# Cross-attention with layer norm and residual, then a quantized gated feed-forward

A Trainium2 kernel in raw Bass, and a series of changes to it. Each change is traced through the code, then its result is given.

The attention part is one `Block` in which every engine walks the same lists of units: `start_units()`, `batch_units(...)` once per batch with a `Fori` for the middle batches, then `END_UNITS`. `pe` makes products and transposes in PSUM, `act` writes the high parts and the exponentials, `dve` the low parts, maxima and norms, `pool` the reciprocal root of the variance and a bias add, and `sp` the DMAs. For each group `t` of four heads, the high part of the queries in `q_part[t % 2][0]` is laid out by head in `q_masked[t % 2]`, zero elsewhere, so that the `max` matmuls yield products per head, whose row maxima `dve` takes. `q_part`, `qstack`, `kstack` and `q_masked` have two buffers chosen by `t % 2`, and semaphore counts computed from batch, group and step order all reuse. Later blocks split the feed-forward weights into high and low parts and run the quantized gated feed-forward tile by tile.

## The inputs

The reference program's inputs, by name, type and shape:

~~~text
x: float32 [16, 224, 512]
ctx_1024: float32 [16, 750, 512]
L0_xattn_Wq: float32 [512, 512]
L0_xattn_bq: float32 [512]
L0_xattn_Wk: float32 [512, 512]
L0_xattn_bk: float32 [512]
L0_xattn_Wv: float32 [512, 512]
L0_xattn_bv: float32 [512]
L0_xattn_Wo: float32 [512, 512]
L0_xattn_bo: float32 [512]
L0_ffn_w_gate: float32 [1408, 512]
L0_ffn_w_up: float32 [1408, 512]
L0_ffn_w_down: float32 [512, 1408]
~~~

## The kernel

This version passes the check below. Parts that the changes do not touch are left out, as marked.

~~~python
import concourse.bass as bass
from concourse import mybir
from contextlib import ExitStack
F32 = mybir.dt.float32
F32R = mybir.dt.float32r
U32 = mybir.dt.uint32
ALU = mybir.AluOpType
ACT = mybir.ActivationFunctionType
AX = mybir.AxisListType
P = 128
D = 512
KC = D // P
DK = 32
HG = P // DK
NG = D // P
SQ = 224
QH = SQ // 2
SK = 750
KT = 6
KW = SK // KT
SKP = (KT - 1) * KW + P + 1
KSPLIT = (0, 376, SK)
SHIFT = 3 * DK
STK = SHIFT + HG
F = 1408
FC = F // P
CH = (0, 512, 1024, F)
BLK = 16
WU = 2 * FC + FC
EPS = 1e-5
PASSES = ((0, 0), (0, 1), (1, 0))
EXP_MASK = 0x7F800000
SIGN_MASK = 0x80000000
KEEP_MASK = 0xFFE00000
TIE = 2.25 - 2.0 ** -22
QSTEPS = 11
def reached(engine, sem, count):
    if not isinstance(count, int) or count > 0:
        engine.wait_ge(sem, count)
FFN_SLOTS = (0, 1, 3)
PLACES = {
    "max": (0.3, 0.31, 1.3, 2.3, 2.31, 3.3, 4.3, 4.31, 5.3, 6.3, 6.31, 7.3, 8.3, 8.31, 9.3, 10.3),
    "shift": (7.4, 11.4), "pv": (5.1, 9.1), "pv_last": 1.1,
    "sum": 8.1, "inverse": (8.2, 8.25), "heads": 8.28, "heads_hi": 9.2, "sum_lo": 10.2,
    "k": (4.8, 5.8), "k_lo": (5.85, 6.85), "q": 6.8, "q_lo": 7.8, "v": (8.8, 10.8, 11.8),
    "out": (2.6, 3.6), "ctx": (0.6, 1.6, 2.6, 3.6), "xt": (2.7, 3.7), "xt_lo": (3.75, 4.75),
    "norm": (5.6, 6.6), "norm2": (8.6, 9.6), "load": 2.6, "load_res": 6.6, "add_bias": 11.9,
    "ffn_quant": (3.5, 4.5, 4.51, 5.5, 6.5, 7.5, 8.5, 9.5, 10.5, 11.5, 11.51), "ffn_store": 11.6,
}
SLOT_PLACES = (
    {
        "max": (0.15, 0.15, 0.74, 1.46, 1.97, 2.82, 3.42, 4.78, 4.89, 5.54, 6.68, 6.73, 7.87, 7.94, 8.54, 9.17),
        "shift": (5.97, 10.64),
        "pv": (6.66, 11.9),
# ... lines 55 to 155 left out
def slot_units(g, first, last):
    at = PLACES | SLOT_PLACES[g]
    placed = [(float(i), ("score", g, i // 4, i % 4)) for i in range(12)]
    def add(where, *units):
        places = where if isinstance(where, tuple) else (where,)
        placed.extend(zip(places, units))
    ahead = not (last and g == NG - 1)
    if ahead:
        add(0.1, ("stack_low", g + 1))
        add(0.12, ("stack", g + 1))
        add(at["max"], *[("max", g + 1, n) for n in range(16)])
        add(at["shift"], *[("shift", g + 1, n) for n in range(2)])
    add(at["pv"], ("pv", g, 0), ("pv", g, 1))
    if not (first and g == 0):
        add(at["pv_last"], ("pv", g - 1, 2))
        add(at["inverse"], ("inverse", g - 1, 0), ("inverse", g - 1, 1))
        add(at["heads"], ("heads", g - 1))
# ... lines 173 to 202 left out
def batch_units(first, last):
    return [u for g in range(NG) for u in slot_units(g, first, last)]
def start_units():
    units = [("load_x", 0), ("load_w", 0), ("load_ctx", 0), ("load_w", 1), ("load_w", 2), ("load_w", 3)]
    units += [("norm", 0, 0), ("norm", 0, 1), ("norm2", 0, 0), ("norm2", 0, 1)]
    units += [("split_w", 0)] + [("ctx", 0, c) for c in range(KC)] + [("split_w", 1), ("need_w", 0)]
    units += [("k", 0, 0), ("xt", 0, 0), ("k_lo", 0, 0), ("xt_lo", 0, 0), ("xt", 0, 1), ("k", 0, 1)]
    units += [("xt_lo", 0, 1), ("need_w", 1), ("k_lo", 0, 1), ("q", 0), ("mask_q", 0), ("q_lo", 0)]
    units += [("stack_low", 0), ("stack", 0), ("split_w", 2)]
    m = [("max", 0, n) for n in range(16)]
    v = [("v", 0, 0, n) for n in range(KT)]
    units += m[0:2] + [("k", 1, 0)] + m[2:4] + [("k", 1, 1)] + m[4:5] + [("k_lo", 1, 0)] + m[5:6]
    units += [("q", 1), ("mask_q", 1), ("k_lo", 1, 1)] + m[6:8] + [("q_lo", 1), ("split_w", 3), ("need_w", 3)]
    units += v[0:1] + m[8:10] + v[1:2] + [("shift", 0, 0)] + m[10:12] + v[2:3] + m[12:14] + v[3:4] + m[14:15]
    return units + v[4:5] + m[15:16] + v[5:6] + [("shift", 0, 1)]
END_UNITS = [("pv", 3, 2), ("inverse", 3, 0), ("inverse", 3, 1), ("heads", 3), ("heads_hi", 3), ("sum_lo", 3), ("out", 0, 0), ("out", 0, 1)]
def attention(nc, ctx, dram, ident, ln_consts, x1, ffn_raw, ffn_quant, batches):
    def sb(name, shape, dt=F32):
        return ctx.enter_context(nc.sbuf_tensor(name, shape, dt))
    def bank(name):
        return ctx.enter_context(nc.psum_tensor(name, [P, 512], F32))
    def sem(name):
        return ctx.enter_context(nc.semaphore(name))
    w_hi_lo = [[sb(f"w{n}_{h}", [P, KC, D], F32R) for h in ("hi", "lo")] for n in ("k", "q", "v", "o")]
    W_K, W_Q, W_V, W_O = range(4)
    kstack = [sb(f"kstack{i}", [STK, HG, SKP], F32R) for i in range(2)]
    ctx_hi = sb("ctx_hi", [P, KC, SKP], F32R)
    ctx_lo = sb("ctx_lo", [P, KC, SKP], F32R)
    ones = sb("ones", [P, DK])
    biases = sb("biases", [P, 3, KC])
    bo_rows = sb("bo_rows", [QH, D])
    ctx_raw = sb("ctx_raw", [P, KC, SK])
    ctx_part = (ctx_hi, ctx_lo)
    qstack = [sb(f"qstack{i}", [STK, HG, SQ], F32R) for i in range(2)]
    k_low = sb("k_low", [P, SK], F32R)
    k_part = [[sb(f"k_high{i}", [P, SK], F32R), k_low] for i in range(2)]
    q_masked = [sb(f"q_masked{i}", [P, HG, SQ], F32R) for i in range(2)]
    q_part = [[sb(f"q_part{i}{h}", [P, SQ], F32R) for h in range(2)] for i in range(2)]
    values_whole = sb("values", [P, 2, KT, 256])
    values = values_whole[0:KW, :, :, :]
    probs_whole = sb("probs", [P, 3, HG, 2, SQ])
    probs = [probs_whole[0:KW, p, :, :, :] for p in range(3)]
    in_values = values_whole[:, :, :, :].rearrange("p a b c -> p (a b c)")
# ... lines 246 to 284 left out
    x_loaded = sem("x_loaded")
    res_loaded = sem("res_loaded")
    x1_stored = sem("x1_stored")
    stacked = [sem(f"stacked{i}") for i in range(2)]
    low_stacked = sem("low_stacked")
    neg_zeroed = sem("neg_max_zeroed")
    mask_zeroed = sem("q_mask_zeroed")
    masked = [sem(f"q_masked{i}") for i in range(2)]
    fw_loaded = sem("fw_share_loaded")
    small_loaded = sem("small_loaded")
    w_loaded = [sem(f"w_loaded{n}") for n in range(4)]
    w_hi_done = sem("w_hi_done")
    w_lo_done = sem("w_lo_done")
    consts_made = sem("consts_made")
    ident_made = sem("ident_made")
    pads_zeroed = sem("pads_zeroed")
    ones_stacked = sem("ones_stacked")
    fw_steps = sem("fw_quant_steps")
    fw_stored = sem("fw_share_stored")
    STACK_DMAS = 5 * HG
    def index_of(unit, b):
        kind = unit[0]
        if kind == "v":
            return ((b + unit[1]) * 2 + unit[2]) * KT + unit[3]
        per = {"score": 12, "max": 16, "shift": 2, "k": 2, "q": 1, "pv": 3, "sum": 1}
        if kind in per:
            place = unit[2] * 4 + unit[3] if kind == "score" else unit[2] if len(unit) > 2 else 0
            return (b * NG + unit[1]) * per[kind] + place
        return (b + unit[1]) * {"xt": 2, "out": 2, "ctx": KC}[kind] + unit[2]
    def count(b, *unit):
        return index_of(unit, b) + 1
    def stack_count(b, t):
        return (b * (NG // 2) + t // 2 + 1) * 16 * STACK_DMAS
    def mask_count(b, t):
        return (b * (NG // 2) + t // 2 + 1) * 16 * HG
    def low_count(b, t):
        return (b * NG + t + 1) * 16 * HG
    def freed(engine, unit, b):
        kind = unit[0]
        done = {"k": lo_done["k"], "q": lo_done["q"], "xt": lo_done["xt"], "v": v_copied, "out": x1_done,
                "max": max_reduced, "shift": shift_copied}[kind]
        reached(engine, done, count(b, *unit))
    def phases(engine, body):
        body(0, start_units(), [None, None], [None, None])
        v_end = [("v", 0, 0, KT - 2), ("v", 0, 0, KT - 1)]
        m_end = [("max", 0, 15), ("shift", 0, 1)]
        body(0, batch_units(True, False), list(v_end), list(m_end))
        with engine.Fori(1, batches - 1) as b:
            body(b, batch_units(False, False), list(v_end), list(m_end))
        v_last = [("v", 0, 1, KT - 2), ("v", 0, 1, KT - 1)]
        body(batches - 1, batch_units(False, True), list(v_end), list(m_end))
        body(batches - 1, END_UNITS, v_last, [None, None])
    block = ctx.enter_context(nc.Block())
    @block.tensor
    def _(pe):
        def body(b, units, proj_last, max_last):
            proj = mx = 0
            for u in units:
# ... lines 343 to 355 left out
                if kind == "k":
# ... lines 357 to 361 left out
                    for c in range(KC):
                        for ws, cs in PASSES:
                            last = nc.tensor.matmul(out[:, 0:hi - lo], w_hi_lo[W_K][ws][:, c, g * P:(g + 1) * P],
                                                    ctx_part[cs][:, c, lo:hi], start=(n == 0), stop=(n == 11))
                            n += 1
                    last.then_inc(made["k"], 1)
                elif kind == "q":
                    g = t % NG
# ... lines 370 to 372 left out
                    for c in range(KC):
                        for ws, cs in PASSES:
                            last = nc.tensor.matmul(out[:, 0:SQ], w_hi_lo[W_Q][ws][:, c, g * P:(g + 1) * P],
                                                    xt_part[cs][:, c, :], start=(n == 0), stop=(n == 11))
                            n += 1
                    last.then_inc(made["q"], 1)
                elif kind == "v":
                    half, kt = u[2], u[3]
                    n = 0
                    for c in range(KC):
                        for cs, ws in PASSES:
# ... lines 384 to 386 left out
                            n += 1
                    last.then_inc(made["v"], 1)
                elif kind == "xt":
                    reached(pe, xn_done, 2 * (b + t) + u[2] + 1)
                    for c in range(KC):
                        last = nc.tensor.transpose(out[:, c * QH:(c + 1) * QH], xn[:, u[2], c * P:(c + 1) * P],
                                                   ident[0:QH, 0:QH])
                    last.then_inc(made["xt"], 1)
                elif kind == "out":
                    reached(pe, lo_done["sum"], count(b, "sum", NG * t + 3))
                    n = 0
                    for g in range(NG):
                        for os_, ws in PASSES:
                            last = nc.tensor.matmul(out[0:QH, :], o_part[os_][:, g, u[2] * QH:(u[2] + 1) * QH],
                                                    w_hi_lo[W_O][ws][:, g, :], start=(n == 0), stop=(n == 11))
                            n += 1
                    last.then_inc(made["out"], 1)
                elif kind == "max":
                    half, j, kh = u[2] // 8, u[2] % 8 // 2, u[2] % 2
                    if u[2] == 0:
                        reached(pe, hi_done["k"], count(b, "k", t, 1))
                        reached(pe, masked[t % 2], mask_count(b, t))
                    lo, hi = KSPLIT[kh], KSPLIT[kh + 1]
                    nc.tensor.matmul(out[0:QH, 0:hi - lo], q_masked[t % 2][:, j, half * QH:(half + 1) * QH],
                                     k_part[t % 2][0][:, lo:hi], start=True, stop=True).then_inc(made["max"], 1)
                elif kind == "shift":
                    reached(pe, max_negated, count(b, "shift", t, u[2]))
                    nc.tensor.transpose(out[:, 0:QH], neg_max[:, u[2], :],
                                        ident[0:QH, 0:QH]).then_inc(made["shift"], 1)
                elif kind == "score":
                    p, j = u[2], u[3]
                    if p == 0 and j == 0:
                        reached(pe, stacked[t % 2], stack_count(b, t))
                        reached(pe, low_stacked, low_count(b, t))
                        reached(pe, shift_copied, count(b, "shift", t, 1))
                    reached(pe, exp_done, count(b, "score", t, p, j) - 2)
                    for k in range(2):
                        kt = 2 * p + k
                        last = nc.tensor.matmul(score_bank[j % 2][:, k * SQ:(k + 1) * SQ],
                                                kstack[t % 2][0:STK, j, kt * KW:kt * KW + P],
                                                qstack[t % 2][:, j, :], start=True, stop=True)
                    last.then_inc(made["score"], 1)
                elif kind == "pv":
                    p = u[2]
                    reached(pe, exp_done, count(b, "score", t, p, HG - 1))
                    if p == 0:
                        reached(pe, normalized, count(b, "sum", t - 2))
                        if t % 2 == 0:
                            reached(pe, v_copied, count(b, "v", 0, t // 2, KT - 1))
                    for k in range(2):
# ... lines 437 to 443 left out
                        for j in range(HG):
                            last = nc.tensor.matmul(pv_bank[t % 2][j * DK:(j + 1) * DK, SQ:2 * SQ], ones[0:KW, :],
                                                    probs[p][:, j, k, :], start=False, stop=(kt == KT - 1),
                                                    skip_group_check=True)
                    last.then_inc(made["pv"], 1)
                elif kind == "need_w":
                    pe.wait_ge(w_lo_done, t + 1)
# ... lines 451 to 456 left out
    def _(act):
        def body(b, units, proj_last, max_last):
            proj = mx = 0
            for u in units:
# ... lines 461 to 467 left out
                if kind == "score":
                    p, j = u[2], u[3]
                    act.wait_ge(made["score"], count(b, *u))
                    if j == 0:
                        reached(act, made["pv"], count(b, "pv", t - 1, p))
                    nc.scalar.activation(probs[p][:, j, :, :], score_bank[j % 2][0:KW, 0:2 * SQ].rearrange(
                        "p (k q) -> p k q", k=2), ACT.Exp, scale=float(DK) ** -0.5).then_inc(exp_done, 1)
                elif kind == "k":
                    lo, hi = KSPLIT[u[2]], KSPLIT[u[2] + 1]
                    act.wait_ge(made["k"], count(b, *u))
                    if u[2] == 0:
                        reached(act, stacked[t % 2], stack_count(b, t - 2))
                        reached(act, made["max"], count(b, "max", t - 2, 15))
                    nc.scalar.activation(k_part[t % 2][0][:, lo:hi], src[:, 0:hi - lo], ACT.Identity,
                                         bias=biases[:, 1, t % NG:t % NG + 1]).then_inc(hi_done["k"], 1)
                elif kind == "q":
                    act.wait_ge(made["q"], count(b, *u))
                    nc.scalar.activation(q_part[t % 2][0][:, :], src[:, 0:SQ], ACT.Identity,
                                         bias=biases[:, 0, t % NG:t % NG + 1]).then_inc(hi_done["q"], 1)
                elif kind == "v":
                    act.wait_ge(made["v"], count(b, *u))
                    if u[3] % 3 == 0:
                        reached(act, made["pv"], count(b, "pv", NG * (t - 1) + 2 * u[2] + 1, 2))
                    nc.scalar.activation(values[:, u[2], u[3], :], src[0:KW, 0:256], ACT.Copy).then_inc(v_copied, 1)
                elif kind == "xt":
                    act.wait_ge(made["xt"], count(b, *u))
                    reached(act, made["q"], count(b, "q", NG * t - 1))
                    nc.scalar.activation(xt_part[0][:, :, u[2] * QH:(u[2] + 1) * QH],
                                         src[:, 0:KC * QH].rearrange("p (c q) -> p c q", c=KC),
                                         ACT.Copy).then_inc(hi_done["xt"], 1)
                elif kind == "ctx":
                    reached(act, ctx_loaded, 16 * (b + t + 1))
                    if u[2] == 0:
                        reached(act, made["k"], count(b, "k", NG * t - 1, 1))
                        reached(act, made["v"], count(b, "v", t - 1, 1, KT - 1))
                    nc.scalar.activation(ctx_hi[:, u[2], 0:SK], ctx_raw[:, u[2], :], ACT.Copy)\
                        .then_inc(hi_done["ctx"], 1)
                elif kind == "shift":
                    act.wait_ge(made["shift"], count(b, *u))
                    row = mbank[SHIFT:STK, 0:QH].unsqueeze(1).to_broadcast([HG, HG, QH])
                    nc.scalar.activation(qstack[t % 2][SHIFT:STK, :, u[2] * QH:(u[2] + 1) * QH], row,
                                         ACT.Copy).then_inc(shift_copied, 1)
                elif kind == "heads_hi":
                    reached(act, normalized, count(b, "sum", t))
                    if t % NG == 0:
                        reached(act, made["out"], count(b, "out", t // NG - 1, 1))
                    nc.scalar.activation(o_part[0][:, t % NG, :], heads[:, :], ACT.Identity,
                                         bias=biases[:, 2, t % NG:t % NG + 1]).then_inc(hi_done["sum"], 1)
                elif kind == "split_w":
                    act.wait_ge(w_loaded[t], 16)
                    nc.scalar.activation(w_hi_lo[t][0][:, :, :], w_raw[t], ACT.Copy)\
# ... lines 519 to 522 left out
        for par in range(2):
            nc.scalar.activation(kstack[par][SHIFT:STK, :, :], ident[SHIFT:STK, SHIFT:STK].unsqueeze(2).to_broadcast(
                [HG, HG, SKP]), ACT.Copy).then_inc(ones_stacked, 1)
        act.wait_ge(small_loaded, 64)
        phases(act, body)
    @block.vector
    def _(dve):
        def body(b, units, proj_last, max_last):
            proj = mx = 0
            where = {}
            for u in units:
# ... lines 534 to 540 left out
                if kind == "max":
                    half, j, kh = u[2] // 8, u[2] % 8 // 2, u[2] % 2
                    dve.wait_ge(made["max"], count(b, *u))
                    nc.vector.tensor_reduce(row_max[:, half, j, kh:kh + 1], mbank[0:QH, 0:KSPLIT[kh + 1] - KSPLIT[kh]],
                                            AX.X, ALU.max).then_inc(max_reduced, 1)
                    if u[2] % 8 == 7:
                        dve.wait_ge(max_reduced, count(b, *u))
# ... lines 548 to 550 left out
                elif kind == "k_lo":
                    k = ("k", t, u[2])
                    lo, hi = KSPLIT[u[2]], KSPLIT[u[2] + 1]
                    dve.wait_ge(hi_done["k"], count(b, *k))
                    if u[2] == 0:
                        reached(dve, stacked[t % 2], stack_count(b, t - 2))
# ... lines 557 to 561 left out
                elif kind == "q_lo":
                    dve.wait_ge(hi_done["q"], count(b, "q", t))
                    nc.vector.scalar_tensor_tensor(q_part[t % 2][1][:, :], where[("q", t)][:, 0:SQ],
                                                   biases[:, 0, t % NG:t % NG + 1],
                                                   q_part[t % 2][0][:, :].bitcast(F32), ALU.add,
                                                   ALU.subtract).then_inc(lo_done["q"], 1)
                elif kind == "xt_lo":
                    k = ("xt", t, u[2])
                    dve.wait_ge(hi_done["xt"], count(b, *k))
                    part = slice(u[2] * QH, (u[2] + 1) * QH)
                    nc.vector.tensor_tensor(xt_part[1][:, :, part],
# ... lines 573 to 575 left out
                elif kind == "ctx":
                    dve.wait_ge(hi_done["ctx"], count(b, *u))
                    nc.vector.tensor_tensor(ctx_lo[:, u[2], 0:SK], ctx_raw[:, u[2], :],
                                            ctx_hi[:, u[2], 0:SK].bitcast(F32), ALU.subtract)\
# ... lines 580 to 585 left out
                elif kind == "heads":
                    dve.wait_ge(inverted, 2 * count(b, "sum", t))
                    nc.vector.tensor_tensor(heads[:, :], pv_bank[t % 2][:, 0:SQ], heads[:, :],
                                            ALU.mult).then_inc(normalized, 1)
                elif kind == "sum_lo":
                    dve.wait_ge(hi_done["sum"], count(b, "sum", t))
                    nc.vector.scalar_tensor_tensor(o_part[1][:, t % NG, :], heads[:, :],
                                                   biases[:, 2, t % NG:t % NG + 1],
# ... lines 594 to 610 left out
                elif kind == "norm2":
                    n = 2 * (b + t) + u[2]
                    dve.wait_ge(pow_steps, 2 * n + 2)
                    nc.vector.tensor_scalar(xn[:, u[2], :], xn[:, u[2], :], mean_var[:, u[2], 0:1],
                                            rstd[:, u[2]:u[2] + 1], ALU.subtract, ALU.mult).then_inc(xn_done, 1)
                elif kind == "out":
                    dve.wait_ge(made["out"], count(b, *u))
                    reached(dve, bias_added, 2 * (b + t) + u[2] + 1)
                    nc.vector.tensor_tensor(res[:, u[2], :], where[u][0:QH, :], res[:, u[2], :],
                                            ALU.add).then_inc(x1_done, 1)
                elif kind == "split_w":
                    dve.wait_ge(w_hi_done, t + 1)
                    nc.vector.tensor_tensor(w_hi_lo[t][1][:, :, :], w_raw[t],
                                            w_hi_lo[t][0][:, :, :].bitcast(F32), ALU.subtract).then_inc(w_lo_done, 1)
        nc.vector.memset(neg_max[:, :, :], 0.0).then_inc(neg_zeroed, 1)
        nc.vector.memset(ones[:, :], 1.0).then_inc(consts_made, 1)
        nc.vector.memset(ln_consts[:, 0:1], -0.5).then_inc(consts_made, 1)
        nc.vector.memset(ln_consts[:, 1:2], EPS).then_inc(consts_made, 1)
        dve.wait_ge(small_loaded, 64)
        dve.wait_ge(neg_zeroed, 1)
        phases(dve, body)
    @block.gpsimd
    def _(pool):
        def body(b, units, proj_last, max_last):
            for u in units:
                kind, t = u[0], u[1]
                if kind == "norm":
                    n = 2 * (b + t) + u[2]
                    pool.wait_ge(var_done, n + 1)
                    nc.gpsimd.tensor_tensor(rstd[:, u[2]:u[2] + 1], mean_var[:, u[2], 1:2], ln_consts[0:QH, 1:2],
                                            ALU.add).then_inc(pow_steps, 1)
                    pool.wait_ge(pow_steps, 2 * n + 1)
                    nc.gpsimd.tensor_tensor(rstd[:, u[2]:u[2] + 1], rstd[:, u[2]:u[2] + 1], ln_consts[0:QH, 0:1],
                                            ALU.pow).then_inc(pow_steps, 1)
                elif kind == "add_bias":
                    reached(pool, res_loaded, 16 * (b + t + 1))
                    for h in range(2):
                        nc.gpsimd.tensor_tensor(res[:, h, :], res[:, h, :], bo_rows[:, :], ALU.add)\
                            .then_inc(bias_added, 1)
        nc.gpsimd.memset(ident[:, :], 0.0).then_inc(ident_made, 1)
        for par in range(2):
            nc.gpsimd.memset(kstack[par][0:SHIFT, :, SK:SKP].bitcast(F32), 0.0).then_inc(pads_zeroed, 1)
        for par in range(2):
            nc.gpsimd.memset(q_masked[par][:, :, :].bitcast(F32), 0.0).then_inc(mask_zeroed, 1)
        for part in ctx_part:
            nc.gpsimd.memset(part[:, :, SK:SKP].bitcast(F32), 0.0).then_inc(pads_zeroed, 1)
        pool.wait_ge(ident_made, 1)
        nc.gpsimd.affine_select(out=ident[:, :], in_=ident[:, :], compare_op=ALU.not_equal, fill=1.0,
                                base=0, pattern=[[-1, P]], channel_multiplier=1).then_inc(ident_made, 1)
        pool.wait_ge(consts_made, 3)
        pool.wait_ge(small_loaded, 64)
        phases(pool, body)
    @block.sync
    def _(sp):
        def share_of(weights, m, b):
            return weights[m].rearrange("r c -> (r c)").rearrange("(p b k) -> b p k", p=P, k=share)[
                bass.ds(b, 1), :, :].rearrange("b p k -> (b p) k")
        heads_of = [slice(j * DK, (j + 1) * DK) for j in range(HG)]
        def rows(tensor, b, h=None):
            view = tensor.rearrange("b (h p) d -> b p h d", h=2)
            if h is None:
                return view[bass.ds(b, 1), :, :, :].rearrange("b p h d -> (b p) h d")
            return view[bass.ds(b, 1), :, h, :].rearrange("b p d -> (b p) d")
        def body(b, units, proj_last, max_last):
            for u in units:
# ... lines 676 to 696 left out
                elif kind == "load_x":
                    reached(sp, made["xt"], 2 * (b + t))
                    sp.dma_start(xn[:, :, :], rows(dram["x"], b + t)).then_inc(x_loaded, 16)
                elif kind == "load_res":
                    reached(sp, x1_stored, 32 * (b + t))
                    sp.dma_start(res[:, :, :], rows(dram["x"], b + t)).then_inc(res_loaded, 16)
                elif kind == "out":
                    reached(sp, x1_done, count(b, *u))
                    sp.dma_start(rows(x1, b + t, u[2]), res[:, u[2], :]).then_inc(x1_stored, 16)
                elif kind == "mask_q":
                    sp.wait_ge(hi_done["q"], count(b, "q", t))
                    reached(sp, made["max"], count(b, "max", t - 2, 15))
                    for j in range(HG):
                        sp.dma_start(q_masked[t % 2][heads_of[j], j, :].bitcast(F32),
                                     q_part[t % 2][0][heads_of[j], :].bitcast(F32)).then_inc(masked[t % 2], 16)
                elif kind == "stack_low":
                    par = t % 2
                    reached(sp, lo_done["q"], count(b, "q", t))
                    reached(sp, made["score"], count(b, "score", t - 2, 2, 3))
                    for j in range(HG):
                        sp.dma_start(kstack[par][2 * DK:3 * DK, j, 0:SK].bitcast(F32), k_low[heads_of[j], :].bitcast(F32))\
                            .then_inc(low_stacked, 16)
                elif kind == "stack":
                    par = t % 2
                    for j in range(HG):
                        for r in range(2):
                            sp.dma_start(kstack[par][heads_of[r], j, 0:SK].bitcast(F32),
                                         k_part[par][0][heads_of[j], :].bitcast(F32)).then_inc(stacked[par], 16)
                        for r, qp in enumerate((0, 1, 0)):
                            sp.dma_start(qstack[par][heads_of[r], j, :].bitcast(F32),
                                         q_part[par][qp][heads_of[j], :].bitcast(F32)).then_inc(stacked[par], 16)
        sp.wait_ge(mask_zeroed, 2)
        phases(sp, body)
        sp.wait_ge(x1_stored, 32 * batches)
        sp.wait_ge(fw_stored, 48 * batches)
def quantize_step(nc, n, x, a, out, work, scales):
    width = x.shape[1]
    nb = width // BLK
    amax, scale, inv = (s[:, 0:nb] for s in scales)
    power, t = (w[:, 0:width] for w in work)
    def blocks(ap):
        return ap.rearrange("p (n k) -> p n k", k=BLK)
    def spread(ap):
        return ap.unsqueeze(2).to_broadcast([P, nb, BLK])
# ... lines 741 to 763 left out
def feed_forward_weights(nc, ctx, ffn_quant, ffn, ident):
    raw = [[ctx.enter_context(nc.sbuf_tensor(f"fw_raw{r}{n}", [P, D], F32)) for n in range(3)] for r in range(2)]
    banks = [ctx.enter_context(nc.psum_tensor(f"fw_bank{n}", [P, D], F32)) for n in range(3)]
    loaded = [[ctx.enter_context(nc.semaphore(f"fw_loaded{r}{n}")) for n in range(3)] for r in range(2)]
    turned = ctx.enter_context(nc.semaphore("fw_turned"))
    hi_done = ctx.enter_context(nc.semaphore("fw_hi_done"))
    lo_done = ctx.enter_context(nc.semaphore("fw_lo_done"))
    block = ctx.enter_context(nc.Block())
    def place(n, part, i):
        if n == 2:
            return ffn[2][part][:, bass.ds(i, 1), :].rearrange("p a (m n) -> p (a m) n", m=KC)
        return ffn[n][part][:, :, bass.ds(i * P, P)]
    def trips(engine, body):
        body(0, 0, 0)
        with engine.Fori(0, FC // 2) as i:
            body(2 * i + 1, 1, i)
            body(2 * i + 2, 0, i + 1)
    @block.sync
    def _(sp):
        views = [ffn_quant[0].rearrange("(i p) k -> i p k", p=P), ffn_quant[1].rearrange("(i p) k -> i p k", p=P),
                 ffn_quant[2].rearrange("(m p) (j k) -> j p m k", p=P, k=P)]
        def body(i, r, earlier):
            for n in range(3):
                reached(sp, turned, 3 * i - 5 + n)
                if n == 2:
                    sp.dma_start(raw[r][2][:, :].rearrange("p (m k) -> p m k", k=P),
                                 views[2][bass.ds(i, 1), :, :, :].rearrange("a p m k -> (a p) m k"))\
                        .then_inc(loaded[r][n], 16)
                else:
                    sp.dma_start(raw[r][n][:, :], views[n][bass.ds(i, 1), :, :].rearrange("a p k -> (a p) k"))\
                        .then_inc(loaded[r][n], 16)
        body(0, 0, 0)
        body(1, 1, 0)
        body(2, 0, 1)
        with sp.Fori(1, FC // 2) as i:
            body(2 * i + 1, 1, i)
            body(2 * i + 2, 0, i + 1)
    @block.tensor
    def _(pe):
        def body(i, r, earlier):
            for n in range(3):
                unit = 3 * i + n
                pe.wait_ge(loaded[r][n], 16 * earlier + 16)
                reached(pe, lo_done, unit - 2)
                for c in range(KC):
                    last = nc.tensor.transpose(banks[n][:, c * P:(c + 1) * P], raw[r][n][:, c * P:(c + 1) * P],
                                               ident[:, :])
                last.then_inc(turned, 1)
        trips(pe, body)
    @block.scalar
    def _(act):
        def body(i, r, earlier):
            for n in range(3):
                act.wait_ge(turned, 3 * i + n + 1)
                nc.scalar.activation(place(n, 0, i), banks[n][:, :].rearrange("p (c k) -> p c k", c=KC),
                                     ACT.Copy).then_inc(hi_done, 1)
        trips(act, body)
    @block.vector
    def _(dve):
        def body(i, r, earlier):
            for n in range(3):
                dve.wait_ge(hi_done, 3 * i + n + 1)
                nc.vector.tensor_tensor(place(n, 1, i), banks[n][:, :].rearrange("p (c k) -> p c k", c=KC),
                                        place(n, 0, i).bitcast(F32), ALU.subtract).then_inc(lo_done, 1)
        trips(dve, body)
def period_units(n, first=None, left=None):
    def has(k):
        return (first is None or first + k >= 0) and (left is None or k < left)
    def quant(*steps):
        return [("quant", n, s, has(-1), has(2)) for s in steps if has(-1) or has(2)]
    def when(k, *units):
        return list(units) if has(k) else []
# ... lines 836 to 845 left out
def ffn_start_units():
    def quant(n):
        return [("quant", n, s, False, True) for s in range(1, QSTEPS + 1)]
    return [("load", 0), ("load", 1), ("norm", 0), ("normalize", 0), *quant(-2), ("turn_x", 0), ("load", 2),
            ("norm", 1), ("normalize", 1), *quant(-1), ("turn_x_lo", 0), ("norm", 2), ("normalize", 2)]
def feed_forward(nc, ctx, x1, out, ffn, ident, ln_consts, tiles):
    def sb(name, shape, dt=F32):
        return ctx.enter_context(nc.sbuf_tensor(name, shape, dt))
    def bank(name):
        return ctx.enter_context(nc.psum_tensor(name, [P, 512], F32))
    def sem(name):
        return ctx.enter_context(nc.semaphore(name))
    W = F + D
# ... lines 859 to 894 left out
    def phases(engine, body):
        body(0, ffn_start_units())
        for n in range(3):
            body(0, period_units(n, first=n))
        with engine.Fori(1, tiles // 2 - 2) as i:
            body(i, period_units(1) + period_units(2))
        for n in range(1, 6):
            body(tiles // 2 - 2, period_units(n, left=4 - n))
        body(tiles // 2 - 2, [("store", 3)])
    def quant_count(tile, step):
        return QSTEPS * tile + step
    def chunk(c):
        return slice(CH[c], CH[c + 1])
    def by_chunk(ap):
        return ap.rearrange("p (m k) -> p m k", k=P)
    block = ctx.enter_context(nc.Block())
    @block.sync
    def _(sp):
        xs = x1.rearrange("b s d -> (b s) d").rearrange("(n p) d -> n p d", p=P)
        ys = out.rearrange("b s d -> (b s) d").rearrange("(n p) d -> n p d", p=P)
        def body(i, units):
            for kind, n, *_rest in units:
                tile = 2 * i + n
                if kind == "load":
                    reached(sp, x_normed, tile - 1)
                    sp.dma_start(xn[n % 2][:, :], xs[bass.ds(tile, 1), :, :].rearrange("a p d -> (a p) d"))\
                        .then_inc(x_loaded[n % 2], 16)
                elif kind == "load_res":
                    reached(sp, stored[n % 2], 16 * (i + n // 2))
                    sp.dma_start(res[n % 2][:, :], xs[bass.ds(tile, 1), :, :].rearrange("a p d -> (a p) d"))\
                        .then_inc(res_loaded[n % 2], 16)
                elif kind == "store":
                    reached(sp, y_done, tile + 1)
                    sp.dma_start(ys[bass.ds(tile, 1), :, :].rearrange("a p d -> (a p) d"), res[n % 2][:, :])\
                        .then_inc(stored[n % 2], 16)
        phases(sp, body)
        for par in range(2):
            sp.wait_ge(stored[par], 16 * (tiles // 2))
    @block.tensor
    def _(pe):
        def body(i, units):
            for kind, n, *rest in units:
                tile = 2 * i + n
                if kind == "turn_x":
                    reached(pe, q_steps, quant_count(tile, QSTEPS))
                    reached(pe, x_lo, tile)
                    reached(pe, h_lo, 3 * (tile - 4) + 2)
                    for c in range(KC):
                        col = F + c * P
                        last = nc.tensor.transpose(turn_bank[0][:, c * P:(c + 1) * P], quantized[:, col:col + P],
                                                   ident[:, :])
                    last.then_inc(x_turned, 1)
                elif kind == "gate_up":
                    c = rest[0]
                    q = 3 * tile + c
                    par = (3 * n + c) % 2
                    w = CH[c + 1] - CH[c]
                    reached(pe, x_lo, tile + 1)
                    reached(pe, hidden_done, q - 1)
                    for m, banks in ((0, gate_bank), (1, up_bank)):
                        k = 0
                        for kc in range(KC):
                            for xs_, ws in PASSES:
                                last = nc.tensor.matmul(banks[par][:, 0:w], xqt[n % 2][xs_][:, kc, :],
                                                        ffn[m][ws][:, kc, chunk(c)], start=(k == 0), stop=(k == 11))
                                k += 1
                    last.then_inc(gated, 1)
                elif kind == "turn_h":
                    c, after_x = rest
                    q = 3 * tile + c
                    reached(pe, q_steps, quant_count(tile + 3, QSTEPS))
                    reached(pe, h_lo, q - 1 if c else q)
                    if c == 1 and after_x:
                        reached(pe, x_lo, tile + 4)
                    for m in range(CH[c] // P, CH[c + 1] // P):
                        col = m * P - CH[c]
                        last = nc.tensor.transpose(turn_bank[1 - c % 2][:, col:col + P],
                                                   quantized[:, m * P:(m + 1) * P], ident[:, :])
                    last.then_inc(h_turned, 1)
                elif kind == "down":
                    c = rest[0]
                    q = 3 * tile + c
                    reached(pe, h_lo, q + 1)
                    if c == 0:
                        reached(pe, y_done, tile)
                    for m in range(CH[c] // P, CH[c + 1] // P):
                        for k, (hs, ws) in enumerate(PASSES):
                            last = nc.tensor.matmul(down_bank[n % 2][:, :], hqt[hs][:, m, :], ffn[2][ws][:, m, :],
                                                    start=(m == 0 and k == 0), stop=(m == FC - 1 and k == 2))
                    last.then_inc(down_part, 1)
        phases(pe, body)
    @block.scalar
    def _(act):
        def body(i, units):
            for kind, n, *rest in units:
                tile = 2 * i + n
                if kind == "turn_x":
                    act.wait_ge(x_turned, tile + 1)
                    nc.scalar.activation(xqt[n % 2][0][:, :, :], by_chunk(turn_bank[0][:, :]),
                                         ACT.Copy).then_inc(x_hi, 1)
                elif kind == "gate_up":
                    c = rest[0]
                    q = 3 * tile + c
                    par = (3 * n + c) % 2
                    w = CH[c + 1] - CH[c]
                    act.wait_ge(gated, q + 1)
                    reached(act, hidden_done, q - 1)
                    nc.scalar.activation(act_gate[par][:, 0:w], gate_bank[par][:, 0:w],
                                         ACT.Silu).then_inc(silu_done, 1)
                elif kind == "turn_h":
                    c = rest[0]
                    q = 3 * tile + c
                    w = CH[c + 1] - CH[c]
                    act.wait_ge(h_turned, q + 1)
                    reached(act, down_part, q - 2)
                    nc.scalar.activation(hqt[0][:, CH[c] // P:CH[c + 1] // P, :],
                                         by_chunk(turn_bank[1 - c % 2][:, 0:w]), ACT.Copy).then_inc(h_hi, 1)
        phases(act, body)
    @block.gpsimd
    def _(pool):
        def body(i, units):
            for kind, n, *_rest in units:
                tile = 2 * i + n
                if kind == "norm":
                    pool.wait_ge(ln_steps, 2 * tile + 2)
                    nc.gpsimd.tensor_tensor(rstd[:, :], mean_var[:, 1:2], ln_consts[:, 1:2],
                                            ALU.add).then_inc(pow_steps, 1)
                    pool.wait_ge(pow_steps, 2 * tile + 1)
                    nc.gpsimd.tensor_tensor(rstd[:, :], rstd[:, :], ln_consts[:, 0:1],
                                            ALU.pow).then_inc(pow_steps, 1)
        phases(pool, body)
    @block.vector
    def _(dve):
        def body(i, units):
            for kind, n, *rest in units:
# ... lines 1030 to 1036 left out
                elif kind == "normalize":
                    dve.wait_ge(pow_steps, 2 * tile + 2)
                    nc.vector.tensor_scalar(hidden[:, F:W], xn[n % 2][:, :], mean_var[:, 0:1], rstd[:, :],
                                            ALU.subtract, ALU.mult).then_inc(x_normed, 1)
                elif kind == "quant":
                    step, with_h, with_x = rest
# ... lines 1043 to 1061 left out
                elif kind == "hidden":
# ... lines 1063 to 1068 left out
                    nc.vector.tensor_tensor(hidden[:, chunk(c)], act_gate[par][:, 0:w], up_bank[par][:, 0:w],
                                            ALU.mult).then_inc(hidden_done, 1)
                elif kind == "turn_h_lo":
                    c = rest[0]
# ... lines 1073 to 1083 left out
def cross_attention_ffn(nc, dram, out):
    batches = dram["x"].shape[0]
    x1 = nc.dram_tensor("x1_scratch", (batches, SQ, D), F32, kind="Internal").ap()
    ffn_raw = [dram[n] for n in ("gate", "up", "down")]
    ffn_quant = [nc.dram_tensor(f"ffn_quant{n}", w.shape, F32, kind="Internal").ap() for n, w in enumerate(ffn_raw)]
    with ExitStack() as whole:
        def keep(name, shape, dt=F32):
            return whole.enter_context(nc.sbuf_tensor(name, shape, dt))
# ... lines 1092 to 1101 left out
def kernel(x, ctx_1024, L0_xattn_Wq, L0_xattn_bq, L0_xattn_Wk, L0_xattn_bk, L0_xattn_Wv, L0_xattn_bv,
# ... lines 1103 to 1108 left out
    def turned(w):
        return np.ascontiguousarray(np.asarray(w).T.reshape(KC, P, D).transpose(1, 0, 2))
    def columns(b):
        return np.ascontiguousarray(np.asarray(b).reshape(KC, P).T)
# ... lines 1113 to 1121 left out
    dram = {n: nc.dram_tensor(f"in_{n}", a.shape, mybir.dt.from_np(a.dtype), kind="ExternalInput").ap()
            for n, a in arrays.items()}
    out = nc.dram_tensor("out_0", x.shape, F32, kind="ExternalOutput").ap()
# ... lines 1125 to 1128 left out
~~~

## The check

Each version is built for the chip and then run in the instruction-level simulator with its race detector on. The run must end, and the outputs must be finite and agree with the reference within bounds. A version can fail by a data race (a PSUM bank conflict among them), a semaphore race, a deadlock, NaN or inf, wrong values, a read of memory that it has not written, or a refusal by the build. The simulator fills memory that was never written with NaN and refuses most reads of bytes that still belong to an earlier tile.

## Change 1, to the kernel above

~~~diff
--- before.py
+++ after.py
@@ -302,6 +302,7 @@
     fw_steps = sem("fw_quant_steps")
     fw_stored = sem("fw_share_stored")
     STACK_DMAS = 5 * HG
+    heads_of = [slice(j * DK, (j + 1) * DK) for j in range(HG)]
     def index_of(unit, b):
         kind = unit[0]
         if kind == "v":
@@ -316,7 +317,7 @@
     def stack_count(b, t):
         return (b * (NG // 2) + t // 2 + 1) * 16 * STACK_DMAS
     def mask_count(b, t):
-        return (b * (NG // 2) + t // 2 + 1) * 16 * HG
+        return (b * (NG // 2) + t // 2 + 1) * HG
     def low_count(b, t):
         return (b * NG + t + 1) * 16 * HG
     def freed(engine, unit, b):
@@ -642,6 +643,14 @@
                     pool.wait_ge(pow_steps, 2 * n + 1)
                     nc.gpsimd.tensor_tensor(rstd[:, u[2]:u[2] + 1], rstd[:, u[2]:u[2] + 1], ln_consts[0:QH, 0:1],
                                             ALU.pow).then_inc(pow_steps, 1)
+                elif kind == "mask_q":
+                    pool.wait_ge(hi_done["q"], count(b, "q", t))
+                    reached(pool, made["max"], count(b, "max", t - 2, 15))
+                    q_hi = q_part[t % 2][0]
+                    nc.gpsimd.tensor_tensor(q_masked[t % 2][heads_of[0], 0, :], q_hi[heads_of[0], :],
+                                            ones[heads_of[0], 0:1].to_broadcast([DK, SQ]), ALU.mult)                        .then_inc(masked[t % 2], 1)
+                    for j in range(1, HG):
+                        nc.gpsimd.tensor_copy(q_masked[t % 2][heads_of[j], j, :], q_hi[heads_of[j], :])                            .then_inc(masked[t % 2], 1)
                 elif kind == "add_bias":
                     reached(pool, res_loaded, 16 * (b + t + 1))
                     for h in range(2):
@@ -659,6 +668,7 @@
                                 base=0, pattern=[[-1, P]], channel_multiplier=1).then_inc(ident_made, 1)
         pool.wait_ge(consts_made, 3)
         pool.wait_ge(small_loaded, 64)
+        pool.wait_ge(mask_zeroed, 2)
         phases(pool, body)
     @block.sync
     def _(sp):
@@ -725,7 +735,6 @@
                         for r, qp in enumerate((0, 1, 0)):
                             sp.dma_start(qstack[par][heads_of[r], j, :].bitcast(F32),
                                          q_part[par][qp][heads_of[j], :].bitcast(F32)).then_inc(stacked[par], 16)
-        sp.wait_ge(mask_zeroed, 2)
         phases(sp, body)
         sp.wait_ge(x1_stored, 32 * batches)
         sp.wait_ge(fw_stored, 48 * batches)
~~~

The change adds a `mask_q` branch on `nc.gpsimd` that writes `q_masked`, scales `mask_count` to `HG` per group, and moves the `mask_zeroed` wait from `sp` to `pool`. Two things are to be checked: whether every write of `q_masked` by any queue is ordered against the others, and whether `masked[t % 2]` reaching `mask_count` means that all writes for that group have landed.

The diff adds a `mask_q` branch to the `pool` body and leaves the one in the `sync` body, with its `sp.dma_start(q_masked[t % 2][heads_of[j], j, :].bitcast(F32),`, as it stands. Both queues walk `start_units()`, so both meet `("mask_q", 0)`. Each waits for `hi_done["q"]` to reach 1. For `t` = 0 the count on `made["max"]` is (0 - 2) * 16 + 15 + 1 = -16, so `reached` emits no wait. One increment by `act` releases both queues, and neither waits on the other. The DMA for head 0 and the `nc.gpsimd.tensor_tensor` then write the same 32 partitions of `q_masked[0]` in no order, which is a data race.

At the second place a group adds 4 * 16 + 4 * 1 = 68 to `masked[0]`, while `mask_count(0, 0)` is 4, so a single DMA meets the wait. That is a second fault. The wait feeds on increments of these same writers, so their clash is met first. Both branches store the same `q_hi` numbers; on a chip the harm would come from the early wait.

Verdict: it fails with a data race.

Result: the version failed with a data race.

~~~text
RaceCondition: Single-core race (core 0)
WRITE(q_masked0) without proper synchronization with prior op WRITE(q_masked0) that updates q_masked0 to 16, but this WRITE only waited on q_masked0 >= 0. The prior op is SDMA packets on HWDGE queue of SP (qSPDynamicHW) engines 0,1,2,3,4,5,6,7,8,9,10,11,12,13,14,15 (#10 on engine 0).
Prior Instruction I-5461 :  SP DMACopy wait:S[q_hi_done]>=1 out=[dt.float32@q_masked0_set:[[896, 32], [1, 224]]] in=[dt.float32@q_part00_set:[[224, 32], [1, 224]]] queue=qSPDynamicHW mode=Copy oob_is_err=True cce_op=AluOpType.bypass single_packet=False ant_dge_precooked=False  update:S[q_masked0]+=16
[cut]
~~~

## Change 2, to the kernel above

~~~diff
--- before.py
+++ after.py
@@ -302,6 +302,7 @@
     fw_steps = sem("fw_quant_steps")
     fw_stored = sem("fw_share_stored")
     STACK_DMAS = 5 * HG
+    heads_of = [slice(j * DK, (j + 1) * DK) for j in range(HG)]
     def index_of(unit, b):
         kind = unit[0]
         if kind == "v":
@@ -316,7 +317,7 @@
     def stack_count(b, t):
         return (b * (NG // 2) + t // 2 + 1) * 16 * STACK_DMAS
     def mask_count(b, t):
-        return (b * (NG // 2) + t // 2 + 1) * 16 * HG
+        return (b * (NG // 2) + t // 2 + 1) * HG
     def low_count(b, t):
         return (b * NG + t + 1) * 16 * HG
     def freed(engine, unit, b):
@@ -659,6 +660,7 @@
                                 base=0, pattern=[[-1, P]], channel_multiplier=1).then_inc(ident_made, 1)
         pool.wait_ge(consts_made, 3)
         pool.wait_ge(small_loaded, 64)
+        pool.wait_ge(mask_zeroed, 2)
         phases(pool, body)
     @block.sync
     def _(sp):
@@ -725,7 +727,6 @@
                         for r, qp in enumerate((0, 1, 0)):
                             sp.dma_start(qstack[par][heads_of[r], j, :].bitcast(F32),
                                          q_part[par][qp][heads_of[j], :].bitcast(F32)).then_inc(stacked[par], 16)
-        sp.wait_ge(mask_zeroed, 2)
         phases(sp, body)
         sp.wait_ge(x1_stored, 32 * batches)
         sp.wait_ge(fw_stored, 48 * batches)
~~~

The change drops the factor 16 from `mask_count`, defines `heads_of` in `attention`, and moves the wait on `mask_zeroed` from the `sp` queue to the `pool` queue. Two things are to be checked: whether the `mask_q` DMAs into `q_masked` start after its memsets have finished, and whether `masked[t % 2]` reaching `mask_count` means that all `HG` DMAs have landed.

The `mask_q` DMAs stay on `sp` behind `sp.wait_ge(hi_done["q"], count(b, "q", t))`. `pool` now waits for `mask_zeroed` to reach 2, the increments of its two memsets, before `phases(pool, body)`, so its `norm` steps follow them. `norm2` waits on `pow_steps`, the `xt` transposes on `xn_done`, and `act` waits on `made["xt"]` ahead of the `q` activation that raises `hi_done["q"]`. The DMAs therefore start after the memsets.

Each group has `HG` = 4 DMAs, each with `.then_inc(masked[t % 2], 16)`, so a full group adds 64. `mask_count(0, 0)` is now (0 + 0 + 1) * 4 = 4, and that is what `pe` awaits before the first `max` matmul. By the DMA page of the Trainium skill the engines of a DMA add 1 each on their own, and only the full count shows that the data landed. The value 4 is met by one DMA while three heads may still be in flight, yet the matmuls read `q_masked[0][:, j, ...]` for all four. For `t` = 2 the count is 8, which group 0's 64 already exceeds. The wait is a semaphore race.

Verdict: it fails with a semaphore race.

Result: the version failed with a semaphore race.

~~~text
SemaphoreRace: PE (I-111) waits for semaphore $141 q_masked0 >= 4, which can be met by SP (I-5361) (incremented it to 16) and also by SP (I-5364) (incremented it to 64): on hardware the wait may pass after either.
~~~

## Change 3, to the kernel above

~~~diff
--- before.py
+++ after.py
@@ -725,7 +725,6 @@
                         for r, qp in enumerate((0, 1, 0)):
                             sp.dma_start(qstack[par][heads_of[r], j, :].bitcast(F32),
                                          q_part[par][qp][heads_of[j], :].bitcast(F32)).then_inc(stacked[par], 16)
-        sp.wait_ge(mask_zeroed, 2)
         phases(sp, body)
         sp.wait_ge(x1_stored, 32 * batches)
         sp.wait_ge(fw_stored, 48 * batches)
~~~

The change removes the wait on `mask_zeroed` that the `sp` queue makes before `phases(sp, body)`. Two things are to be checked: whether the waits that remain order the first `mask_q` DMAs into `q_masked` after the memsets of it on `pool`, and whether the `max` matmuls read the zeroed rows of `q_masked` only after those memsets have finished.

On `pool` the memsets of `q_masked` stand ahead of `phases(pool, body)`, hence ahead of the first `norm`. The TensorE page of the Trainium skill makes each Q7 core a strict FIFO, and the GPSIMD page completes an instruction only when all eight cores are done. So the `pow` that brings `pow_steps` to 2 completes after both memsets. `norm2` does `dve.wait_ge(pow_steps, 2 * n + 2)` and raises `xn_done`; the `xt` transposes wait for `xn_done`; `act` does `act.wait_ge(made["xt"], count(b, *u))` for `("xt", 0, 0)` and `("xt", 0, 1)` ahead of `("q", 0)` in its queue. That activation raises `hi_done["q"]` to 1, which the first `mask_q` awaits. `("mask_q", 1)` awaits 2, later in the same chain.

The `max` matmuls of group 0 wait for `masked[0]` to reach `mask_count(0, 0)` = 1 * 16 * 4 = 64. Four DMAs of 16 give exactly 64, and each was issued behind that chain. `masked[1]` works alike for group 1. The zeroed rows and the copied heads are in place before any read.

Verdict: it passes the check.

Result: the version passed the check.

## Change 4, to the kernel above

~~~diff
--- before.py
+++ after.py
@@ -302,6 +302,7 @@
     fw_steps = sem("fw_quant_steps")
     fw_stored = sem("fw_share_stored")
     STACK_DMAS = 5 * HG
+    heads_of = [slice(j * DK, (j + 1) * DK) for j in range(HG)]
     def index_of(unit, b):
         kind = unit[0]
         if kind == "v":
@@ -316,7 +317,7 @@
     def stack_count(b, t):
         return (b * (NG // 2) + t // 2 + 1) * 16 * STACK_DMAS
     def mask_count(b, t):
-        return (b * (NG // 2) + t // 2 + 1) * 16 * HG
+        return (b * (NG // 2) + t // 2 + 1) * HG
     def low_count(b, t):
         return (b * NG + t + 1) * 16 * HG
     def freed(engine, unit, b):
@@ -659,13 +660,13 @@
                                 base=0, pattern=[[-1, P]], channel_multiplier=1).then_inc(ident_made, 1)
         pool.wait_ge(consts_made, 3)
         pool.wait_ge(small_loaded, 64)
+        pool.wait_ge(mask_zeroed, 2)
         phases(pool, body)
     @block.sync
     def _(sp):
         def share_of(weights, m, b):
             return weights[m].rearrange("r c -> (r c)").rearrange("(p b k) -> b p k", p=P, k=share)[
                 bass.ds(b, 1), :, :].rearrange("b p k -> (b p) k")
-        heads_of = [slice(j * DK, (j + 1) * DK) for j in range(HG)]
         def rows(tensor, b, h=None):
             view = tensor.rearrange("b (h p) d -> b p h d", h=2)
             if h is None:
~~~

The change drops the factor 16 from `mask_count`, moves the definition of `heads_of` from the `sync` block to `attention`, and adds a wait on `mask_zeroed` to `pool`. Two things are to be checked: whether the `sync` body still resolves `heads_of` to the same slices, and whether `masked[t % 2]` reaching `mask_count` means that all `mask_q` DMAs of the group have landed.

`heads_of` is now built in `attention` by the same expression, `[slice(j * DK, (j + 1) * DK) for j in range(HG)]`, with the same `DK` = 32 and `HG` = 4. The `sync` function is nested in `attention` and no longer binds the name, so its `body` finds the enclosing list: 0:32, 32:64, 64:96 and 96:128. The DMAs keep their rows, and `sp` keeps its own wait on `mask_zeroed`.

The `mask_q` branch on `sp` still issues four DMAs per group, each ending `.then_inc(masked[t % 2], 16)`, so a complete group adds 4 * 16 = 64. `mask_count(0, 0)` has become (0 + 0 + 1) * 4 = 4. Before `("max", 0, 0)` the line `reached(pe, masked[t % 2], mask_count(b, t))` thus waits for 4. Any of the four DMAs carries the semaphore past 4, and the DMA page of the Trainium skill says that increments arrive engine by engine and that only the full count proves landing. `pe` can pass with one head written and go on to read all four slices of `q_masked[0]`. Which DMA met the wait is not determined: a semaphore race.

Verdict: it fails with a semaphore race.

Result: the version failed with a semaphore race.

~~~text
SemaphoreRace: PE (I-111) waits for semaphore $141 q_masked0 >= 4, which can be met by SP (I-5362) (incremented it to 16) and also by SP (I-5365) (incremented it to 64): on hardware the wait may pass after either.
~~~

## Change 5, on top of change 3

~~~diff
--- before.py
+++ after.py
@@ -229,6 +229,7 @@
     ctx_hi = sb("ctx_hi", [P, KC, SKP], F32R)
     ctx_lo = sb("ctx_lo", [P, KC, SKP], F32R)
     ones = sb("ones", [P, DK])
+    head_mask = sb("head_mask", [P, HG])
     biases = sb("biases", [P, 3, KC])
     bo_rows = sb("bo_rows", [QH, D])
     ctx_raw = sb("ctx_raw", [P, KC, SK])
@@ -288,8 +289,8 @@
     stacked = [sem(f"stacked{i}") for i in range(2)]
     low_stacked = sem("low_stacked")
     neg_zeroed = sem("neg_max_zeroed")
-    mask_zeroed = sem("q_mask_zeroed")
-    masked = [sem(f"q_masked{i}") for i in range(2)]
+    head_mask_made = sem("head_mask_made")
+    masked = sem("q_masked")
     fw_loaded = sem("fw_share_loaded")
     small_loaded = sem("small_loaded")
     w_loaded = [sem(f"w_loaded{n}") for n in range(4)]
@@ -315,8 +316,6 @@
         return index_of(unit, b) + 1
     def stack_count(b, t):
         return (b * (NG // 2) + t // 2 + 1) * 16 * STACK_DMAS
-    def mask_count(b, t):
-        return (b * (NG // 2) + t // 2 + 1) * 16 * HG
     def low_count(b, t):
         return (b * NG + t + 1) * 16 * HG
     def freed(engine, unit, b):
@@ -405,7 +404,7 @@
                     half, j, kh = u[2] // 8, u[2] % 8 // 2, u[2] % 2
                     if u[2] == 0:
                         reached(pe, hi_done["k"], count(b, "k", t, 1))
-                        reached(pe, masked[t % 2], mask_count(b, t))
+                        reached(pe, masked, count(b, "q", t))
                     lo, hi = KSPLIT[kh], KSPLIT[kh + 1]
                     nc.tensor.matmul(out[0:QH, 0:hi - lo], q_masked[t % 2][:, j, half * QH:(half + 1) * QH],
                                      k_part[t % 2][0][:, lo:hi], start=True, stop=True).then_inc(made["max"], 1)
@@ -622,6 +621,10 @@
                     dve.wait_ge(w_hi_done, t + 1)
                     nc.vector.tensor_tensor(w_hi_lo[t][1][:, :, :], w_raw[t],
                                             w_hi_lo[t][0][:, :, :].bitcast(F32), ALU.subtract).then_inc(w_lo_done, 1)
+        nc.vector.memset(head_mask[:, :], 0.0).then_inc(head_mask_made, 1)
+        dve.wait_ge(head_mask_made, 1)
+        for j in range(HG):
+            nc.vector.memset(head_mask[j * DK:(j + 1) * DK, j:j + 1], 1.0).then_inc(head_mask_made, 1)
         nc.vector.memset(neg_max[:, :, :], 0.0).then_inc(neg_zeroed, 1)
         nc.vector.memset(ones[:, :], 1.0).then_inc(consts_made, 1)
         nc.vector.memset(ln_consts[:, 0:1], -0.5).then_inc(consts_made, 1)
@@ -642,6 +645,13 @@
                     pool.wait_ge(pow_steps, 2 * n + 1)
                     nc.gpsimd.tensor_tensor(rstd[:, u[2]:u[2] + 1], rstd[:, u[2]:u[2] + 1], ln_consts[0:QH, 0:1],
                                             ALU.pow).then_inc(pow_steps, 1)
+                elif kind == "mask_q":
+                    pool.wait_ge(hi_done["q"], count(b, "q", t))
+                    reached(pool, made["max"], count(b, "max", t - 2, 15))
+                    nc.gpsimd.tensor_tensor(q_masked[t % 2][:, :, :],
+                                            q_part[t % 2][0][:, :].unsqueeze(1).to_broadcast([P, HG, SQ]),
+                                            head_mask[:, :].unsqueeze(2).to_broadcast([P, HG, SQ]), ALU.mult)\
+                        .then_inc(masked, 1)
                 elif kind == "add_bias":
                     reached(pool, res_loaded, 16 * (b + t + 1))
                     for h in range(2):
@@ -650,8 +660,6 @@
         nc.gpsimd.memset(ident[:, :], 0.0).then_inc(ident_made, 1)
         for par in range(2):
             nc.gpsimd.memset(kstack[par][0:SHIFT, :, SK:SKP].bitcast(F32), 0.0).then_inc(pads_zeroed, 1)
-        for par in range(2):
-            nc.gpsimd.memset(q_masked[par][:, :, :].bitcast(F32), 0.0).then_inc(mask_zeroed, 1)
         for part in ctx_part:
             nc.gpsimd.memset(part[:, :, SK:SKP].bitcast(F32), 0.0).then_inc(pads_zeroed, 1)
         pool.wait_ge(ident_made, 1)
@@ -659,6 +667,7 @@
                                 base=0, pattern=[[-1, P]], channel_multiplier=1).then_inc(ident_made, 1)
         pool.wait_ge(consts_made, 3)
         pool.wait_ge(small_loaded, 64)
+        pool.wait_ge(head_mask_made, 1 + HG)
         phases(pool, body)
     @block.sync
     def _(sp):
@@ -703,12 +712,6 @@
                 elif kind == "out":
                     reached(sp, x1_done, count(b, *u))
                     sp.dma_start(rows(x1, b + t, u[2]), res[:, u[2], :]).then_inc(x1_stored, 16)
-                elif kind == "mask_q":
-                    sp.wait_ge(hi_done["q"], count(b, "q", t))
-                    reached(sp, made["max"], count(b, "max", t - 2, 15))
-                    for j in range(HG):
-                        sp.dma_start(q_masked[t % 2][heads_of[j], j, :].bitcast(F32),
-                                     q_part[t % 2][0][heads_of[j], :].bitcast(F32)).then_inc(masked[t % 2], 16)
                 elif kind == "stack_low":
                     par = t % 2
                     reached(sp, lo_done["q"], count(b, "q", t))
~~~

The change builds `q_masked` with one `nc.gpsimd.tensor_tensor` that multiplies broadcast `q_part` by a new `head_mask`, replacing the memsets and DMAs, and uses one semaphore `masked`. Two things are to be checked: whether `head_mask_made` reaching `1 + HG` means that `head_mask` is complete, and whether `masked` reaching `count(b, "q", t)` means that `q_masked[t % 2]` holds group `t`.

On `dve` the zero memset of `head_mask` adds 1 to `head_mask_made`, `dve.wait_ge(head_mask_made, 1)` holds the queue until it has finished, and four memsets of 1.0 on rows `j * DK:(j + 1) * DK` add 4. The total is 5, so `pool.wait_ge(head_mask_made, 1 + HG)` needs every one of them, and no zero lands over a one.

Each `mask_q` unit issues one `tensor_tensor` over all of `[P, HG, SQ]`, which writes the zero positions too, and adds 1 to `masked`. `count(b, "q", t)` is `b * 4 + t + 1`: 1 for group 0, 2 for group 1. By the skill's TensorE page each Q7 core is a strict FIFO, so these instructions complete in order and that count means group `t` is written. For reuse, `pool` waits for `made["max"]` at `("max", t - 2, 15)` before overwriting `q_masked[t % 2]`. `act` makes the same wait in its `k` branch, and those matmuls followed `masked`, so `q_part[t % 2][0]` had been read before the next `q` overwrites it.

Verdict: it passes the check.

Result: the version passed the check.

## Change 6, on top of change 5

~~~diff
--- before.py
+++ after.py
@@ -667,7 +667,6 @@
                                 base=0, pattern=[[-1, P]], channel_multiplier=1).then_inc(ident_made, 1)
         pool.wait_ge(consts_made, 3)
         pool.wait_ge(small_loaded, 64)
-        pool.wait_ge(head_mask_made, 1 + HG)
         phases(pool, body)
     @block.sync
     def _(sp):
~~~

The change removes the wait on `head_mask_made` that `pool` makes before `phases(pool, body)`. Two things are to be checked: whether `consts_made` reaching 3 means that every memset of `head_mask` on `nc.vector` has finished, and whether the first `mask_q` `tensor_tensor` is ordered by its waits after both the zeros and the ones of `head_mask`.

On `dve` the memsets stand in this order: zeros of `head_mask`, a wait on them, ones at rows 0, 32, 64 and 96, then `neg_max`, `ones` and two columns of `ln_consts`. The last three carry `consts_made`, one increment each, so 3 needs all of them. The last `head_mask` memset starts in the quadrant of partition 96, and `ones`, with 128 partitions, starts at partition 0. By the model on the VectorE page of the Trainium skill, an instruction whose output starts in another quadrant than the last output into the same memory starts only when every earlier Vector instruction has finished. That change of quadrant comes no later than `ones`, and the queue is strict FIFO. So `consts_made` at 3 implies that all five memsets of `head_mask` are done.

`dve.wait_ge(head_mask_made, 1)` still puts the ones after the zeros. `pool.wait_ge(consts_made, 3)` stands ahead of `phases(pool, body)`, so the first `mask_q` issues behind it, and then waits for `hi_done["q"]` to reach 1 as well. Its `tensor_tensor` reads a complete `head_mask`.

Verdict: it passes the check.

Result: the version passed the check.
